# A change to a kernel

A Trainium2 kernel in raw Bass. Each change is traced through the code before it is run; then its result is given, and at the end why.

## The inputs

From the reference program:

~~~python
kernel_name = 'mk_recurrent_d4_jaxref_r8_efa8a8'
~~~

The reference program's inputs, by name, type and shape:

~~~text
L0_attn_x: float32 [2, 512, 256]
L0_attn_w_qkv: float32 [256, 6144]
L0_attn_w_o: float32 [2048, 256]
L0_ffn_gate_w: float32 [256, 8]
L0_ffn_w1: float32 [8, 256, 1024]
L0_ffn_b1: float32 [8, 1024]
L0_ffn_w2: float32 [8, 1024, 256]
L0_ffn_b2: float32 [8, 256]
L0_ffn_wd: float32 [8, 256, 32]
L0_ffn_wu: float32 [8, 32, 256]
L0_ffn_sw1: float32 [256, 1024]
L0_ffn_sb1: float32 [1024]
L0_ffn_sw2: float32 [1024, 256]
L0_ffn_sb2: float32 [256]
L0_ffn_swd: float32 [256, 32]
L0_ffn_swu: float32 [32, 256]
L1_attn_time_first: float32 [256]
L1_attn_time_mix_k: float32 [1, 1, 256]
L1_attn_time_mix_v: float32 [1, 1, 256]
L1_attn_time_mix_r: float32 [1, 1, 256]
L1_attn_xx: float32 [1, 1, 256]
L1_attn_aa: float32 [1, 1, 256]
L1_attn_bb: float32 [1, 1, 256]
L1_attn_pp: float32 [1, 1, 256]
L1_attn_w_key: float32 [256, 256]
L1_attn_w_value: float32 [256, 256]
L1_attn_w_rec: float32 [256, 256]
L1_attn_w_out: float32 [256, 256]
L1_ffn_weight: float32 [256, 256]
L1_ffn_scale_weight: float32 [256]
L1_ffn_bias: float32 [256]
L2_attn_w_qkv: float32 [256, 768]
L2_attn_w_dense: float32 [256, 256]
L2_ffn_Wg: float32 [8, 256, 256]
L2_ffn_Wu: float32 [8, 256, 256]
L2_ffn_Wd: float32 [8, 256, 256]
L2_ffn_Wr: float32 [256, 8]
L2_ffn_temperature: float32 [1]
L3_attn_wq: float32 [256, 256]
L3_attn_wk: float32 [256, 256]
L3_attn_wv: float32 [256, 256]
L3_attn_wo: float32 [256, 256]
L3_attn_lq1: float32 [32]
L3_attn_lk1: float32 [32]
L3_attn_lq2: float32 [32]
L3_attn_lk2: float32 [32]
L3_ffn_W1: float32 [1024, 256]
L3_ffn_W2: float32 [256, 1024]
L3_ffn_W3: float32 [1024, 256]
~~~

## The kernel

This version passes the check below. Parts that the changes do not touch are left out, as marked.

~~~python
from contextlib import ExitStack
import numpy as np
import concourse.bass as bass
from concourse import mybir
F32 = mybir.dt.float32
I32 = mybir.dt.int32
F32R = mybir.dt.float32r
ALU = mybir.AluOpType
ACT = mybir.ActivationFunctionType
AX = mybir.AxisListType
P = 128
B, S, D = 2, 512, 256
T = B * S
NT = T // P
DC = D // P
ST = S // P
LN_EPS = 1e-5
NH, DH = 16, 128
NE, CAP, FF, RANK = 8, 160, 1024, 32
NF = FF // P
SLOTS = 2 * CAP
# ... lines 22 to 32 left out
H3, G3 = 8, 16
# ... lines 34 to 37 left out
def constants():
# ... lines 39 to 53 left out
    c[:, C_SEL:C_SEL + 2] = (i[:, None] // G3) % 2 == np.arange(2)[None, :]
# ... lines 55 to 71 left out
def build(nc, a, out, layers=4):
    ctx = ExitStack()
    with ctx:
        def sem(name):
            return ctx.enter_context(nc.semaphore(name))
        def sb(name, shape, dt=F32):
            return ctx.enter_context(nc.sbuf_tensor(name, shape, dt))
        def twinned(name, shape):
# ... lines 80 to 86 stand in the diff
        s_tok = twinned("s_tok", [P, NT, D])
        g_tok = sb("g_tok", [P, NT, D])
        con = sb("con", [P, C_END])
        ones = sb("ones", [P, P])
        ones_r = sb("ones_r", [P, P])
        stats = sb("stats", [P, NT, 6])
        meanvar = sb("meanvar", [P, NT, 2])
# ... lines 94 to 97 left out
        arenaB = twinned("arenaB", [P, 16384])
        arenaC = twinned("arenaC", [P, 12800])
        arenaD = twinned("arenaD", [P, 2 * (WPACK + 2 * D)])
        small = twinned("small", [P, 1536])
        def part(arena, at, n, **kw):
            v = arena[:, at:at + n]
            return v.rearrange(kw.pop("r"), **kw) if "r" in kw else v
        vals = part(arenaB, 0, NH * T, r="p (h t) -> p h t", h=NH)
        wqkv = [part(arenaC, 768 * q, 768, r="p (c w) -> p c w", c=DC) for q in range(2)]
        wo = part(arenaC, 1536, NH * D, r="p (h d) -> p h d", h=NH)
        qT = [part(arenaC, 5632 + 1024 * q, T) for q in range(2)]
        kT = [part(arenaC, 7680 + 1024 * q, T) for q in range(2)]
        vT = [part(arenaC, 9728 + 1024 * q, T) for q in range(2)]
        acc = [part(arenaC, 11776 + S * b, S) for b in range(B)]
# ... lines 112 to 115 left out
        acc_hi = [part(arenaD, 5632 + S * b, S) for b in range(B)]
# ... lines 117 to 128 left out
        xe = [part(arenaC, 5632 + 768 * q, 768, r="p (s d) -> p s d", s=3) for q in range(2)]
        xeT = [part(arenaC, 640 * q, 640, r="p (c n) -> p c n", c=DC) for q in range(2)]
        hE = part(arenaC, 1280, NF * SLOTS, r="p (f n) -> p f n", f=NF)
        aE = arenaC[0:RANK, 3840:3840 + SLOTS]
        yE = [part(arenaC, 7168 + 768 * q, 768, r="p (s d) -> p s d", s=3) for q in range(2)]
        wexp_hi = [part(arenaC, 8704, 4096), part(arenaB, 0, 4096)]
# ... lines 135 to 137 left out
        hE_hi = part(arenaB, 4096, NF * SLOTS, r="p (f n) -> p f n", f=NF)
        xeT_lo = [part(arenaB, 6656 + 640 * q, 640, r="p (c n) -> p c n", c=DC) for q in range(2)]
        hS = part(arenaB, 0, NF * T, r="p (f t) -> p f t", f=NF)
        sw = part(arenaB, 8192, DC * FF + NF * D + DC * RANK + NF + D)
# ... lines 142 to 145 left out
        hS_hi = [part(arenaD, WPACK + 2 * D, NF * S, r="p (f t) -> p f t", f=NF), part(arenaC, 0, NF * S, r="p (f t) -> p f t", f=NF)]
        sb2 = sw[:, WPACK:WPACK + D]
        swu = arenaB[0:RANK, 12616:12616 + D]
        aS = arenaB[0:RANK, 12872:12872 + T]
        got = [part(arenaC, 8704 + NT * D * k, NT * D, r="p (t d) -> p t d", t=NT) for k in range(2)]
        gate = part(small, 0, DC * NE, r="p (c e) -> p c e", c=DC)
        gate_hi = part(small, 1440, DC * NE, r="p (c e) -> p c e", c=DC)
        lgT = arenaC[0:NE, 0:T]
# ... lines 154 to 157 left out
        before = part(small, 336, 128, r="p (t k e) -> p t k e", t=NT, k=2)
# ... lines 159 to 173 left out
        w_rwkv = part(arenaB, 13896, 4 * DC * D, r="p (i c o) -> p i c o", i=4, c=DC)
        w_lin = part(arenaC, 4160, DC * D, r="p (c o) -> p c o", c=DC)
        lin_scale, lin_bias = part(arenaC, 4672, D), part(arenaC, 4928, D)
        vec = part(small, 756, 16, r="p (i c) -> p i c", i=8)
        offs = part(small, 772, 6, r="p (i c) -> p i c", i=3)
        mixed = part(arenaB, 0, 3 * DC * T, r="p (i c t) -> p i c t", i=3, c=DC)
        kk, vv, rr = (part(arenaB, 6144 + 2048 * i, DC * T, r="p (c t) -> p c t", c=DC) for i in range(3))
        first = part(small, 780, 16, r="p (i c b) -> p i c b", i=4, c=DC)
        w_qkv2 = part(arenaC, 0, DC * (768 + E2), r="p (c n) -> p c n", c=DC)
        w_dense = part(arenaC, 1552, DC * D, r="p (c n) -> p c n", c=DC)
        w_qkv3 = part(arenaC, 2064, DC * 768, r="p (c n) -> p c n", c=DC)
        w_out3 = part(arenaD, 1536, DC * D, r="p (c n) -> p c n", c=DC)
        qkv2 = part(arenaB, 0, NT * 768, r="p (t n) -> p t n", t=NT)
        rot = part(arenaB, 6144, 1024, r="p (t h e) -> p t h e", t=4, h=H2)
        prod = part(arenaB, 7168, 1024, r="p (t h e) -> p t h e", t=4, h=H2)
        ctx_tok = part(arenaB, 8192, NT * D, r="p (t n) -> p t n", t=NT)
        ctxT = part(arenaB, 10240, DC * T, r="p (c t) -> p c t", c=DC)
        tree = part(arenaB, 12288, 1024)
        sc2 = part(arenaB, 13312, 256, r="p (s u m) -> p s u m", s=2, u=2)
        mx2 = part(arenaB, 13568, 128, r="p (s m) -> p s m", s=2)
        wexp2 = [part(arenaD, 1536 * q, 1536, r="p (i c n) -> p i c n", i=3, c=DC) for q in range(2)]
        w_qkv2_hi = part(arenaC, 10752, DC * (768 + E2), r="p (c n) -> p c n", c=DC)
        wexp2_hi = [m.rearrange("p (i c n) -> p i c n", i=3, c=DC)
                    for m in (arenaB[:, 13696:15232], xn[:, 0:6, :].rearrange("p t d -> p (t d)"))]
        gu_hi = [part(arenaC, 6208, DC * T, r="p (f t) -> p f t", f=DC), part(arenaD, 3072, DC * T, r="p (f t) -> p f t", f=DC)]
        gu = [part(arenaC, 8704 + 2048 * q, DC * T, r="p (f t) -> p f t", f=DC) for q in range(2)]
        gs = [part(arenaC, 5184 + 512 * q, S) for q in range(2)]
# ... lines 201 to 204 left out
        xlo3 = part(arenaC, 0, DC * T, r="p (c t) -> p c t", c=DC)
        w_qkv3_hi = part(arenaB, 0, DC * 768, r="p (c n) -> p c n", c=DC)
        w_gate3_hi = part(arenaB, 1536, DC * FF, r="p (c n) -> p c n", c=DC)
        w_up3_hi = part(arenaB, 3584, DC * FF, r="p (c n) -> p c n", c=DC)
        w_gate3 = part(arenaD, 3072, DC * FF, r="p (c n) -> p c n", c=DC)
        w_up3 = part(arenaD, 5120, DC * FF, r="p (c n) -> p c n", c=DC)
        w_down3 = part(arenaD, 7168, NF * D, r="p (f d) -> p f d", f=NF)
# ... lines 212 to 218 stand in the diff
        yT3 = part(arenaC, 0, DC * T, r="p (c t) -> p c t", c=DC)
        q3T = g_tok[:, :, :].rearrange("p a d -> p (a d)").rearrange("p (c t) -> p c t", c=DC)
        kz = [s_tok[:, :, :].rearrange("p a d -> p (a d)").rearrange("p (c t) -> p c t", c=DC),
              part(arenaB, 5632, DC * T, r="p (c t) -> p c t", c=DC)]
        hid3 = part(arenaB, 8192, NF * T, r="p (f t) -> p f t", f=NF)
        sq3 = part(arenaD, 0, 1024, r="p (q n) -> p q n", q=2)
# ... lines 225 to 228 left out
        lam = part(small, 1420, 8)
# ... lines 230 to 232 left out
        rows_d = nc.dram_tensor("rows", (NE * SLOTS, D), F32, kind="Internal").ap()
# ... lines 234 to 283 left out
        gate3_ready, up3_ready, silu3_done, hid3_done = sem("gate3_ready"), sem("up3_ready"), sem("silu3_done"), sem("hid3_done")
        sc3_ready, exp3_done, causal_done, av_ready, norm3_done = sem("sc3_ready"), sem("exp3_done"), sem("causal_done"), sem("av_ready"), sem("norm3_done")
# ... lines 286 to 290 left out
        XLO = [xlo, None, xlo, xlo3]
# ... lines 292 to 295 left out
        HID_BANKS = 4
# ... lines 297 to 300 left out
        block = ctx.enter_context(nc.Block())
        @block.sync
        def _(sp):
# ... lines 304 to 309 left out
            sp.dma_start(lam_in[:, :, :], a["lam"].to_broadcast([P, 128]).rearrange("p (i n) -> p i n", i=4)).then_inc(lam_in_s, 16)
# ... lines 311 to 313 left out
            sp.dma_start(slots_d.rearrange("(p n) d -> p n d", p=P),
                         arenaB[:, 0:NE * SLOTS // P * D].rearrange("p (n d) -> p n d", d=D)).then_inc(slots_zero, 16)
# ... lines 316 to 364 left out
            if layers > 1:
                sp.dma_start(w_rwkv, a["w_rwkv"].rearrange("p (i c o) -> p i c o", i=4, c=DC)).then_inc(w1_in, 16)
                sp.dma_start(part(arenaC, 4160, DC * D), a["w_lin"]).then_inc(wlin_in, 16)
                sp.dma_start(lin_scale, a["lin_scale"].to_broadcast([P, D])).then_inc(wlin_in, 16)
                sp.dma_start(lin_bias, a["lin_bias"].to_broadcast([P, D])).then_inc(wlin_in, 16)
            if layers > 2:
                sp.wait_ge(x_done, NT // 2)
                sp.dma_start(part(arenaD, 7168, NF * D), a["w_down3"]).then_inc(wff3_in, 16)
                sp.dma_start(part(arenaC, 0, 2064), a["w2"]).then_inc(w2_in, 16)
# ... lines 374 to 387 left out
                sp.dma_start(part(arenaC, 2064, 1536), a["w3"][:, 0:1536]).then_inc(w3_in, 16)
# ... lines 389 to 405 left out
        def _(pool):
            pool.memset(mhalf[:, :], -0.5).then_inc(filled, 1)
            pool.memset(ones[:, :], 1.0).then_inc(filled, 1)
            pool.memset(arenaB[:, 0:NE * SLOTS // P * D], 0.0).then_inc(filled, 1)
# ... lines 410 to 417 left out
            def rotary_attention():
                def heads(s0, which):
                    return qkv2[:, 4 * s0:4 * s0 + 4, which * D:(which + 1) * D]
                def table(at, half=None):
                    v = con[:, at:at + D]
# ... lines 423 to 429 left out
                for which in range(2):
                    v = heads(1, which)
# ... lines 432 to 434 left out
                    link(pool.tensor_tensor(v, v, r3, ALU.add))
                link(pool.memset(sc2[:, 0, 1, :], 4.0 * BLOCKED))
                for s0, u0 in ((0, 0), (1, 0), (1, 1)):
                    link(pool.tensor_tensor(p3, heads(s0, 0), heads(u0, 1), ALU.mult))
                    src = p3.rearrange("p t (h e) -> p (t h) e", h=H2)
                    for lv, w in enumerate((8, 4, 2, 1)):
# ... lines 441 to 443 left out
                        link(pool.tensor_tensor(dst, src[:, :, 0:w], src[:, :, w:2 * w], ALU.add))
# ... lines 445 to 447 left out
                for s0 in range(2):
# ... lines 449 to 452 left out
                    pool.tensor_tensor(ctx_tok[:, 4 * s0:4 * s0 + 4, :], r3, p3, ALU.add).then_inc(ctx_done, 1)
# ... lines 454 to 456 left out
            def split_qkv(h, q, turn):
                pool.wait_ge(wqkv_in[q], 16 * turn + 16)
                pool.tensor_tensor(r(wqkv_hi[q]), wqkv[q], ones[:, 0:1].unsqueeze(1).to_broadcast([P, DC, 3 * DH]), ALU.mult
# ... lines 460 to 462 left out
            def rest_k(h, q, b):
                sl = slice(b * S, (b + 1) * S)
                pool.wait_ge(kfull_done, 2 * h + b + 1)
                pool.tensor_tensor(r(klo[q][:, sl]), klo[q][:, sl], rounded(kT[q][:, sl]), ALU.subtract).then_inc(klo_done, 1)
            def split_sums(h, b):
                pool.wait_ge(acc_done, ACC0 + 8 * h + 4 * b + 4)
                pool.tensor_tensor(r(acc_hi[b]), acc[b], ones[:, 0:1].to_broadcast([P, S]), ALU.mult).then_inc(acc_rounded, 1)
                pool.wait_ge(acc_rounded, 2 * h + b + 1)
                pool.tensor_tensor(r(acc[b]), acc[b], rounded(acc_hi[b]), ALU.subtract).then_inc(acc_split, 1)
            def head(h, q, turn, first=False):
# ... lines 473 to 483 left out
            head(0, 0, 1, first=True)
            with pool.Fori(0, NH // 2 - 2) as pair:
                head(2 * pair + 1, 1, pair + 1)
                head(2 * pair + 2, 0, pair + 2)
            head(NH - 3, 1, NH // 2 - 1)
# ... lines 489 to 521 left out
            def split_flat(n, v, hi):
                pool.tensor_tensor(r(hi), v, ones[:, 0:1].to_broadcast([P, v.shape[1]]), ALU.mult).then_inc(wq_rounded, 1)
                pool.wait_ge(wq_rounded, n)
                pool.tensor_tensor(r(v), v, rounded(hi), ALU.subtract).then_inc(wq_split, 1)
            if layers > 2:
                pool.wait_ge(w2_in, 16)
                split_flat(1, part(arenaC, 0, DC * (768 + E2)), part(arenaC, 10752, DC * (768 + E2)))
                pool.wait_ge(had_copied, 4)
                for stage, (src, dst) in enumerate([(had_b, w_down3), (w_down3, had_b), (had_b, w_down3)]):
                    step = 1 << stage
                    v = [m.rearrange("p (u two w) d -> p u two (w d)", two=2, w=step) for m in (src, dst)]
                    pool.tensor_tensor(v[1][:, :, 0], v[0][:, :, 0], v[0][:, :, 1], ALU.add).then_inc(had_done, 1)
# ... lines 534 to 537 left out
            if layers > 3:
                pool.wait_ge(w3_in, 32)
                split_flat(2, part(arenaC, 2064, DC * 768), part(arenaB, 0, DC * 768))
                for i in (1, 0):
                    if i == 0:
                        rsqrt(3)
                    for n in range(2):
                        pool.wait_ge(ff3_rounded, 4 * (1 - i) + 2 * n + 2)
                        v, h = part(arenaD, 3072 + 2048 * i + 1024 * n, 1024), part(arenaB, 1536 + 2048 * i + 1024 * n, 1024)
                        pool.tensor_tensor(r(v), v, rounded(h), ALU.subtract).then_inc(ff3_split, 1)
                for t in range(NT):
                    pool.wait_ge(qkv_done, 2 * NT + 2 * t + 2)
                    if t >= 2:
                        pool.wait_ge(ms_done, t - 1)
                    pool.tensor_tensor(sq3[:, t % 2, :], qk3[:, t, :], qk3[:, t, :], ALU.mult).then_inc(sq_done, 1)
                pool.wait_ge(rms_done, 1)
# ... lines 554 to 562 stand in the diff
        def _(pe):
            def turn_xn(layer):
                pe.wait_ge(con_in, 16)
                for t in range(NT):
                    pe.wait_ge(xn_done, NT * layer + t + 1)
                    for c in range(DC):
                        o = bank[t // 2][:, (t % 2) * 256 + c * P:(t % 2) * 256 + (c + 1) * P]
                        mm = pe.transpose(o, xn[:, t, c * P:(c + 1) * P], ident)
                    mm.then_inc(turn_ready, 1)
# ... lines 572 to 577 left out
            def logits_rows():
                pe.wait_ge(gate_split, 1)
                for b in range(B):
                    for c in range(DC):
                        lhs, rhs = [m[:, c, :] for m in (gate_hi, gate)], [m[:, c, b * S:(b + 1) * S] for m in (xnT, xlo)]
                        product(pe, bank[b][0:NE, :], lhs, rhs, c == 0, False)
                        mm = pe.matmul(bank[b][0:NE, :], r(lhs[1]), r(rhs[1]), start=False, stop=c == DC - 1)
                    mm.then_inc(lgT_ready, 1)
            def logits_turn():
                pe.wait_ge(lgT_done, 2)
                for t in range(NT):
                    mm = pe.transpose(bank[2][:, t * NE:(t + 1) * NE], lgT[:, t * P:(t + 1) * P], ident[0:NE, 0:NE])
                mm.then_inc(logits_ready, 1)
            def places():
                pe.wait_ge(oh_done, 1)
                pe.matmul(bank[7][:, 0:128], con[:, C_TRI:C_TRI + P], oh.rearrange("p t k e -> p (t k e)"), start=True, stop=False)
                pe.matmul(bank[7][:, 0:128], ones[:, :], before.rearrange("p t k e -> p (t k e)"), start=False, stop=True
                          ).then_inc(place_ready, 1)
            PROJ = [(0, 0), (1, 0), (0, 1), (1, 1), (2, 0), (2, 1)]
            def project_tile(h, q, n, first=False):
# ... lines 598 to 604 left out
                for c in range(DC):
                    mm = product(pe, bank[n % 3][:, :], [m[q][:, c, w * DH:(w + 1) * DH] for m in (wqkv_hi, wqkv)],
                                 [m[:, c, b * S:(b + 1) * S] for m in (xnT, xlo)], c == 0, c == DC - 1)
                mm.then_inc(proj_ready, 1)
            def score(h, q, n):
                b = n // ST
                if n % ST == 0:
# ... lines 612 to 616 left out
            def colsum(h, b, whole=False):
                pe.wait_ge(vals_done, 2 * h + b + 1)
                if whole:
                    pe.wait_ge(acc_done, ACC0 + 8 * h + 4 * b + 4)
                    pe.matmul(bank[7][:, :], ones[:, :], acc[b], start=True, stop=True).then_inc(colsum_ready, 1)
# ... lines 622 to 625 left out
            def head(h, q, first=False, last=False):
# ... lines 627 to 647 left out
            head(0, 0, first=True)
            with pe.Fori(0, NH // 2 - 1) as pair:
                head(2 * pair + 1, 1)
                head(2 * pair + 2, 0)
            head(NH - 1, 1, last=True)
# ... lines 653 to 655 left out
            for t in range(NT):
# ... lines 657 to 660 left out
                for h in range(NH):
# ... lines 662 to 664 left out
                    mm = pe.matmul(bank[t // 2][:, (t % 2) * D:(t % 2 + 1) * D], vals[:, h, t * P:(t + 1) * P], wo[:, h, :],
                                   start=(h == 0), stop=(h == NH - 1))
                mm.then_inc(s_ready, 1)
            pe.wait_ge(s_done, NT // 2)
            def turn(e, pair, q):
                pe.wait_ge(xe_in[q], 32 * pair + 32)
                pe.wait_ge(xeT_done, 2 * e + 2)
                for c in range(DC):
                    for s, rows in enumerate(SROWS):
                        mm = pe.transpose(bank[c][:, s * P:s * P + rows], xe[q][0:rows, s, c * P:(c + 1) * P],
                                          ident[0:rows, 0:rows])
                    mm.then_inc(xeT_ready, 1)
            def hidden(e, q):
                pe.wait_ge(w_split, 4 * e + 2)
                pe.wait_ge(xeT_done, TURN0 + 2 * e + 2)
                for n in range(NF + 1):
# ... lines 681 to 685 left out
                    for c in range(DC):
                        w = [m[q][:, c, f * P:(f + 1) * P] if n else v[q][:, c, :] for m, v in ((w1_hi, wd_hi), (w1, wd))]
                        mm = product(pe, bank[2 + n % HID_BANKS][0:P if n else RANK, 0:SLOTS], w,
                                     [m[q][:, c, :] for m in (xeT, xeT_lo)], c == 0, c == DC - 1)
                    mm.then_inc(hid_ready, 1)
            def rows_of(e, turn, q):
                pe.wait_ge(w2exp0_in[q], 48 * turn + 48)
                for s, rows in enumerate(SROWS):
# ... lines 694 to 703 left out
                    mm = pe.matmul(o, aE[:, s * P:s * P + rows], wu[q], start=False, stop=True)
                    if s:
                        mm.then_inc(y_ready, 1)
# ... lines 707 to 719 left out
            for b in range(B):
                for f in range(NF + 1):
# ... lines 722 to 724 left out
                    for c in range(DC):
                        w = [m[:, c, f * P:(f + 1) * P] if f < NF else v[:, c, :] for m, v in ((sw1_hi, swd_hi), (sw1, swd))]
                        mm = product(pe, bank[n % 4][0:P if f < NF else RANK, :], w, [m[:, c, b * S:(b + 1) * S] for m in (xnT, xlo)],
                                     c == 0, c == DC - 1)
                    mm.then_inc(shid_ready, 1)
            pe.wait_ge(shid_done, B * (NF + 1))
# ... lines 731 to 733 left out
            for t in range(NT):
                b = t // ST
                o = bank[4 + t // 2][:, (t % 2) * D:(t % 2 + 1) * D]
                for f in range(NF):
                    if t % ST == 0:
                        pe.wait_ge(hS_split, NF * b + f + 1)
                    product(pe, o, [hS_hi[b][:, f, t % ST * P:(t % ST + 1) * P], hS[:, f, t * P:(t + 1) * P]],
                            [m[:, f, :] for m in (sw2_hi, sw2)], f == 0, False)
                pe.matmul(o, aS[:, t * P:(t + 1) * P], swu, start=False, stop=True).then_inc(sh_ready, 1)
            def token_major(lhs, w, first_bank, free, ready):
                for t in range(NT):
                    if free and t % 2 == 0:
                        free(t // 2)
                    for c in range(DC):
                        mm = pe.matmul(bank[first_bank + t // 2][:, (t % 2) * D:(t % 2 + 1) * D], lhs[:, c, t * P:(t + 1) * P],
                                       w[:, c, :], start=(c == 0), stop=(c == DC - 1))
                    mm.then_inc(ready, 1)
            def qkv_rows(w, w_hi, layer):
                for t in range(NT):
# ... lines 753 to 758 left out
                    for o, w0, n in ((bank[b0][:, :], 0, 512), (bank[b0 + 1][:, 0:n1], 512, n1)):
                        for c in range(DC):
                            mm = product(pe, o, [m[:, c, t * P:(t + 1) * P] for m in (xnT, XLO[layer])],
                                         [m[:, c, w0:w0 + n] for m in (w_hi, w)], c == 0, c == DC - 1)
                    mm.then_inc(qkv_ready, 1)
            if layers > 1:
# ... lines 765 to 767 left out
                for i in (0, 2, 1):
                    for b in range(B):
                        pe.wait_ge(mix_done, B * (0, 2, 1)[i] + b + 1)
                        for o in range(DC):
                            if n >= 4:
                                pe.wait_ge(kr_done, n - 3)
                            for c in range(DC):
                                mm = pe.matmul(bank[4 + n % 4][:, :], w_rwkv[:, i, c, o * P:(o + 1) * P],
                                               mixed[:, i, c, b * S:(b + 1) * S], start=(c == 0), stop=(c == DC - 1))
                            mm.then_inc(kvr_ready, 1)
# ... lines 778 to 789 left out
            if layers > 2:
# ... lines 791 to 794 left out
                def gate_up(e, q):
                    pe.wait_ge(gateup_split, e + 1)
                    for n in range(4):
                        f, b = n // 2, n % 2
                        for i, (rdy, done) in enumerate(((gate_ready, silu2_done), (up_ready, gu_done))):
                            pe.wait_ge(done, 4 * e + n + 1)
                            for c in range(DC):
                                mm = product(pe, bank[2 * i + n % 2][:, :], [m[q][:, i, c, f * P:(f + 1) * P] for m in (wexp2_hi, wexp2)],
                                             [m[:, c, b * S:(b + 1) * S] for m in (xnT, xlo)], c == 0, c == DC - 1)
                            mm.then_inc(rdy, 1)
                def down(e, q):
                    pe.wait_ge(gu_split, 4 * e + 4)
                    pe.wait_ge(down_split, e + 1)
                    for t in range(NT):
                        if t % 2 == 0:
                            pe.wait_ge(e2_done, 8 * e + t + 2)
                        for f in range(DC):
                            mm = product(pe, bank[4 + t // 2][:, (t % 2) * D:(t % 2 + 1) * D], [m[q][:, f, t * P:(t + 1) * P] for m in (gu_hi, gu)],
                                         [m[q][:, 2, f, :] for m in (wexp2_hi, wexp2)], f == 0, f == DC - 1)
                        mm.then_inc(e2_ready, 1)
# ... lines 815 to 823 left out
                for t in range(NT):
                    for c in range(DC):
                        mm = pe.transpose(bank[t // 2][:, (t % 2) * 256 + c * P:(t % 2) * 256 + (c + 1) * P],
                                          ctx_tok[:, t, c * P:(c + 1) * P], ident)
                    mm.then_inc(ctxT_ready, 1)
# ... lines 829 to 831 left out
            if layers > 3:
# ... lines 833 to 836 left out
                def turn_qk(t):
# ... lines 838 to 841 left out
                    for j in range(4):
                        mm = pe.transpose(bank[4 + t % 4][:, j * P:(j + 1) * P], qk3[:, t, j * P:(j + 1) * P], ident)
                    mm.then_inc(qkT_ready, 1)
                pe.wait_ge(ff3_split, 4)
                for n in range(2 * NF):
                    f, b = n // 2, n % 2
                    for i, (w, rdy, done) in enumerate((((w_gate3_hi, w_gate3), gate3_ready, silu3_done),
# ... lines 849 to 851 left out
                        for c in range(DC):
                            mm = product(pe, bank[2 * i + n % 2][:, :], [m[:, c, f * P:(f + 1) * P] for m in w],
                                         [m[:, c, b * S:(b + 1) * S] for m in (xnT, xlo3)], c == 0, c == DC - 1)
                        mm.then_inc(rdy, 1)
                    if n >= 6 and n % 2 == 0 and (n - 6) // 2 < 5:
                        turn_qk((n - 6) // 2)
                for t in range(5, NT):
                    turn_qk(t)
                pe.wait_ge(qT_done, NT)
# ... lines 861 to 893 stand in the diff
                    for f in range(NF):
                        mm = pe.matmul(bank[t // 2][:, (t % 2) * D:(t % 2 + 1) * D], hid3[:, f, t * P:(t + 1) * P], w_down3[:, f, :],
# ... lines 896 to 902 stand in the diff
            link = Link(dve, dve_link)
            dve.sem_inc(vals_done, VALS0)
            dve.sem_inc(y_done, Y0)
            dve.sem_inc(acc_done, ACC0)
            def residual(layer, i):
                sl = slice(2 * i, 2 * i + 2)
                pair = [m[:, sl, :].rearrange("p a d -> p (a d)") for m in (x, s_tok, g_tok)]
# ... lines 910 to 922 left out
                dve.tensor_tensor(pair[0], pair[0], g, ALU.add).then_inc(x_done, 1)
                dve.wait_ge(x_done, NT // 2 * layer + i + 1)
            def statistics(layer, i):
# ... lines 926 to 931 left out
                sl = slice(2 * i, 2 * i + 2)
                dve.tensor_scalar(veps[:, sl], meanvar[:, sl, 1], LN_EPS, None, ALU.add).then_inc(ln_var, 1)
# ... lines 934 to 958 left out
            def rest_q(h, q, b):
                dve.wait_ge(q_done, 2 * h + b + 1)
                sl = slice(b * S, (b + 1) * S)
                dve.scalar_tensor_tensor(r(qlo[q][:, sl]), bank[2 if b else 0][:, :], DH ** -0.5, rounded(qT[q][:, sl]),
                                         ALU.mult, ALU.subtract).then_inc(qlo_done, 1)
            for b in range(B):
# ... lines 965 to 969 left out
            def invert(h, n):
                dve.wait_ge(exp_done, EXP0 + 8 * h + n + 1)
                dve.reciprocal(rowinv[:, n % 4:n % 4 + 1], rowsum[:, n % 4:n % 4 + 1]).then_inc(inv_done, 1)
            def accumulate(h, n):
                inv = rowinv[:, n % 4:n % 4 + 1]
                dve.wait_ge(inv_done, 8 * h + n + 1)
                if n % ST == 0:
                    ins = dve.tensor_scalar(acc[n // ST], prob[n % 4], inv, None, ALU.mult)
                else:
                    dve.wait_ge(acc_done, ACC0 + 8 * h + n)
                    ins = dve.scalar_tensor_tensor(acc[n // ST], prob[n % 4], inv, acc[n // ST], ALU.mult, ALU.add)
# ... lines 981 to 987 left out
            def head(h, q, first=False, last=False):
# ... lines 989 to 1004 left out
            head(0, 0, first=True)
            with dve.Fori(0, NH // 2 - 1) as pair:
                head(2 * pair + 1, 1)
                head(2 * pair + 2, 0)
            head(NH - 1, 1, last=True)
# ... lines 1010 to 1026 left out
            link(dve.scalar_tensor_tensor(lg, oh[:, :, 0, :], OUT_OF_REACH, lg, ALU.mult, ALU.add))
# ... lines 1028 to 1030 left out
            for t in range(1, NT):
                if t == 1:
                    link(dve.tensor_copy(before[:, 1, :, :], oh[:, 0, :, :]))
                else:
                    link(dve.tensor_tensor(before[:, t, :, :], before[:, t - 1, :, :], oh[:, t - 1, :, :], ALU.add))
# ... lines 1036 to 1045 left out
            dve.tensor_scalar(put_at[:, :, :], slot, NO_SLOT, None, ALU.add).then_inc(at_done, 1)
            link(dve.tensor_scalar(pos, pos, CAP - 1.0, None, ALU.min))
            dve.tensor_tensor(get_at[:, :, :], base, pos, ALU.add).then_inc(at_done, 1)
# ... lines 1049 to 1061 left out
            def expert(e, q, pair, last=False):
# ... lines 1063 to 1074 left out
                dve.tensor_tensor(yE[q][:, 0:2, :], bank[6][:, :].rearrange("p (s d) -> p s d", s=2),
                                  b2[q].unsqueeze(1).to_broadcast([P, 2, D]), ALU.add).then_inc(y_done, 1)
                dve.wait_ge(y_ready, 2 * e + 2)
                dve.tensor_tensor(yE[q][0:SROWS[2], 2, :], y_bank(2), b2[q][0:SROWS[2], :], ALU.add).then_inc(y_done, 1)
# ... lines 1079 to 1100 left out
            for i in range(NT // 2):
                dve.wait_ge(sh_ready, 2 * i + 2)
                dve.scalar_tensor_tensor(s_tok[:, 2 * i:2 * i + 2, :], bank[4 + i][:, :].rearrange("p (t d) -> p t d", t=2), 0.2,
                                         got[0][:, 2 * i:2 * i + 2, :], ALU.mult, ALU.add).then_inc(ffn_done, 1)
# ... lines 1105 to 1147 left out
            if layers > 1:
# ... lines 1149 to 1173 left out
                for b in range(B):
# ... lines 1175 to 1181 left out
                    link(dve.tensor_tensor(f[3], f[3], kk[:, :, b * S:b * S + 1], ALU.add))
                    link(dve.reciprocal(mixed[:, 0, :, sl], kk[:, :, sl]))
                    dve.reciprocal(mixed[:, 0, :, b * S:b * S + 1], f[3]).then_inc(inv1_done, 1)
                for b in range(B):
                    sl = slice(b * S, (b + 1) * S)
# ... lines 1187 to 1191 left out
                    link(dve.tensor_tensor(n0, n0, first[:, 2, :, b:b + 1], ALU.add))
# ... lines 1193 to 1196 left out
                for i in range(NT // 2):
                    dve.wait_ge(g_ready, 2 * i + 2)
                    dve.tensor_tensor(g_tok[:, 2 * i:2 * i + 2, :], bank[i][:, :].rearrange("p (t d) -> p t d", t=2),
                                      lin_bias.unsqueeze(1).to_broadcast([P, 2, D]), ALU.add).then_inc(ffn_done, 1)
                between(1)
            if layers > 2:
# ... lines 1203 to 1230 left out
                def add_expert(e, q, last=False):
                    for t in range(NT):
                        dve.wait_ge(e2_ready, 8 * e + 2 * (t // 2) + 2)
                        w = gw[:, t, e:e + 1] if isinstance(e, int) else gw[:, t, bass.ds(e, 1)]
                        dve.scalar_tensor_tensor(g_tok[:, t, :], bank[4 + t // 2][:, (t % 2) * D:(t % 2 + 1) * D], w,
                                                 g_tok[:, t, :], ALU.mult, ALU.add).then_inc(e2_done, 1)
# ... lines 1237 to 1259 left out
                def divide():
                    dve.wait_ge(sexp_done, 1)
                    link(dve.tensor_tensor(mx2, sc2[:, :, 0, :], sc2[:, :, 1, :], ALU.add))
                    link(dve.reciprocal(mx2, mx2))
# ... lines 1264 to 1277 left out
            if layers > 3:
                dve.wait_ge(lam_in_s, 16)
                for i in range(2):
                    link(dve.tensor_tensor(lam_in[:, 2 * i, :], lam_in[:, 2 * i, :], lam_in[:, 2 * i + 1, :], ALU.mult))
                    dve.tensor_reduce(lam[:, i:i + 1], lam_in[:, 2 * i, :], AX.X, ALU.add).then_inc(lam_sum, 1)
                dve.wait_ge(lam_exp, 1)
                link(dve.tensor_tensor(lam[:, 2:3], lam[:, 1:2], lam[:, 0:1], ALU.subtract))
                link(dve.tensor_scalar(lam[:, 2:3], lam[:, 2:3], LAMBDA_INIT, None, ALU.subtract))
                mean, root = (m[:, :, :].rearrange("p t g -> p (t g)") for m in (rms, rmsr))
                def newton():
# ... lines 1288 to 1290 left out
                    link(dve.tensor_scalar(step3, step3, -0.5, 1.5, ALU.mult, ALU.add))
                    dve.tensor_tensor(root, root, step3, ALU.mult).then_inc(rms_done, 1)
                def keys3(t):
                    dve.wait_ge(qT_done, t + 1)
                    dve.wait_ge(qkT_ready, t + 1)
                    for j in range(2):
                        dve.tensor_scalar(kz[j][:, :, t * P:(t + 1) * P], bank[4 + t % 4][:, 256:512].rearrange("p (c n) -> p c n", c=DC),
                                          con[:, C_SEL + j:C_SEL + j + 1], None, ALU.mult).then_inc(kz_done, 1)
                for t in range(NT):
                    dve.wait_ge(sq_done, t + 1)
                    dve.tensor_reduce(rms[:, t, :], sq3[:, t % 2, :].rearrange("p (g e) -> p g e", e=G3), AX.X, ALU.add).then_inc(ms_done, 1)
                dve.wait_ge(ms_done, NT)
                link(dve.tensor_scalar(mean, mean, 1.0 / G3, RMS_EPS, ALU.mult, ALU.add))
                dve.reciprocal(root, mean).then_inc(inverse_done, 1)
                for n in range(2 * NF):
                    f, b = n // 2, n % 2
                    dve.wait_ge(up3_ready, n + 1)
                    dve.wait_ge(silu3_done, n + 1)
                    dve.tensor_tensor(hid3[:, f, b * S:(b + 1) * S], bank[2 + n % 2][:, :], gs3[n % 2], ALU.mult).then_inc(hid3_done, 1)
                    if n == 1:
                        newton()
                    if n >= 7 and n % 2 == 1 and (n - 7) // 2 < 5:
# ... lines 1313 to 1334 stand in the diff
                                      ).then_inc(ffn_done, 1)
                between(3)
        @block.scalar
        def _(act):
            act.sem_inc(exp_done, EXP0)
            act.sem_inc(xeT_done, TURN0)
            def turned(layer):
# ... lines 1342 to 1355 left out
            def exponent(h, n):
                r = n % 4
                act.wait_ge(max_done, 8 * h + n + 1)
                act.activation(prob[r], prob[r], ACT.Exp, bias=negmax[:, r:r + 1],
                               accum_out=rowsum[:, r:r + 1]).then_inc(exp_done, 1)
            def head(h, q, first=False, last=False):
# ... lines 1362 to 1377 left out
            act.copy(ones_r[:, :].bitcast(F32R), ones[:, :]).then_inc(ones_rounded, 1)
            for b in range(B):
# ... lines 1380 to 1385 left out
            head(0, 0, first=True)
            with act.Fori(0, NH // 2 - 1) as pair:
                head(2 * pair + 1, 1)
                head(2 * pair + 2, 0)
            head(NH - 1, 1, last=True)
            act.wait_ge(lg_shift, 1)
            act.activation(ex, ex, ACT.Exp).then_inc(ex_done, 1)
            act.wait_ge(lg_shift, 2)
            act.activation(gap, gap, ACT.Exp).then_inc(ex_done, 1)
# ... lines 1395 to 1439 left out
            for b in range(B):
# ... lines 1441 to 1457 left out
            if layers > 1:
                turned(1)
                act.wait_ge(vec_in, 32)
                def act_exponentials():
                    for b in range(B):
                        act.wait_ge(low_done, b + 1)
                        act.activation(kk[:, :, b * S:(b + 1) * S], kk[:, :, b * S:(b + 1) * S], ACT.Exp).then_inc(e_done, 1)
                        act.activation(first[:, 1, :, b:b + 1], first[:, 1, :, b:b + 1], ACT.Exp).then_inc(e_done, 1)
                for i in (0, 2):
                    if i:
                        act_exponentials()
                    for b in range(B):
# ... lines 1470 to 1483 left out
            def qkv_copy(layer, first=0, end=NT):
                for t in range(first, end):
                    act.wait_ge(qkv_ready, NT * (layer - 2) + t + 1)
                    b0 = QKV_BANK[t % 3]
                    qk, v = (qkv2[:, t, 0:512], qkv2[:, t, 512:768]) if layer == 2 else (qk3[:, t, :], v3[:, t, :])
# ... lines 1489 to 1492 left out
            if layers > 2:
# ... lines 1494 to 1505 left out
                act.activation(gw, dist, ACT.Exp, scale=-1.0 / 0.1).then_inc(gexp_done, 1)
                act.activation(fb, dist, ACT.Exp, scale=-1.0 / 0.3).then_inc(gexp_done, 1)
# ... lines 1508 to 1529 left out
                act.activation(sc2, sc2, ACT.Exp).then_inc(sexp_done, 1)
# ... lines 1531 to 1536 left out
                if layers > 3:
                    act.wait_ge(w3_in, 32)
                    act.wait_ge(ctx_done, 2)
                    for n in range(4):
                        act.copy(r(part(arenaB, 3584 + 512 * n, 512)), part(arenaD, 5120 + 512 * n, 512)).then_inc(ff3_rounded, 1)
# ... lines 1542 to 1546 left out
            if layers > 3:
                turned(3)
                act.wait_ge(wgate3_in, 16)
                for n in range(4):
                    act.copy(r(part(arenaB, 1536 + 512 * n, 512)), part(arenaD, 3072 + 512 * n, 512)).then_inc(ff3_rounded, 1)
                act.wait_ge(lam_sum, 2)
                act.activation(lam[:, 0:2], lam[:, 0:2], ACT.Exp).then_inc(lam_exp, 1)
                qkv_copy(3)
                def queries3(t):
                    act.wait_ge(qkT_ready, t + 1)
                    act.copy(q3T[:, :, t * P:(t + 1) * P], bank[4 + t % 4][:, 0:256].rearrange("p (c n) -> p c n", c=DC)
                             ).then_inc(qT_done, 1)
                for n in range(2 * NF):
                    act.wait_ge(gate3_ready, n + 1)
                    if n >= 2:
                        act.wait_ge(hid3_done, n - 1)
                    act.activation(gs3[n % 2], bank[n % 2][:, :], ACT.Silu).then_inc(silu3_done, 1)
                    if n == 1:
                        act.wait_ge(inverse_done, 1)
                        act.activation(rmsr[:, :, :], rmsr[:, :, :], ACT.Sqrt).then_inc(root_done, 1)
                    if n >= 7 and n % 2 == 1 and (n - 7) // 2 < 5:
# ... lines 1568 to 1580 stand in the diff
    return np.ascontiguousarray(w.reshape(k // P, P, n).transpose(1, 0, 2).reshape(P, -1))
def layout(i):
    f = {k: np.asarray(v) for k, v in i.items()}
    w = f["L0_attn_w_qkv"].reshape(DC, P, 3, NH, DH).transpose(3, 1, 0, 2, 4)
    d = {
        "x": f["L0_attn_x"].reshape(T, D),
        "con": constants(),
# ... lines 1588 to 1605 left out
        "lam": np.concatenate([f[f"L3_attn_{k}"] for k in ("lq1", "lk1", "lq2", "lk2")]).reshape(1, 128),
# ... lines 1607 to 1616 left out
def kernel(**inputs):
# ... lines 1618 to 1627 left out
    return r.results[0]["out_x"].reshape(B, S, D)
~~~

## The check

Each version is built for the chip and then run in the instruction-level simulator with its race detector on. The run must end, and the outputs must be finite and agree with the reference within bounds. A version can fail by a data race, a semaphore race, a deadlock, NaN or inf, wrong values, a read of memory that it has not written, or a refusal by the build. The simulator fills memory that was never written with NaN and refuses most reads of bytes that still belong to an earlier tile.

## Change 1, to the kernel above

~~~diff
--- before.py
+++ after.py
@@ -80,7 +80,8 @@
             with nc.sbuf_tensor(name + "_rounded", shape, F32) as second:
                 TWIN[name] = second
             return sb(name, shape)
-        bank = [ctx.enter_context(nc.psum_tensor(f"bank{i}", [P, 512], F32)) for i in range(8)]
+        pairs = [ctx.enter_context(nc.psum_tensor(f"banks{i}", [P, 1024], F32)) for i in range(4)]
+        bank = [pairs[i // 2][:, 512 * (i % 2):512 * (i % 2) + 512] for i in range(8)]
         x = sb("x", [P, NT, D])
         xn = twinned("xn", [P, NT, D])
         xnT = twinned("xnT", [P, DC, T])
@@ -212,7 +213,12 @@
         had_b = part(arenaC, 6208, NF * D, r="p (f d) -> p f d", f=NF)
         qk3 = part(arenaC, 4096, NT * 512, r="p (t n) -> p t n", t=NT)
         v3 = part(arenaC, 8192, NT * D, r="p (t n) -> p t n", t=NT)
-        prob3 = part(arenaC, 4096, 4096, r="p (q h n) -> p q h n", q=2, h=4)
+        prob3 = part(arenaC, 4096, 4096, r="p (q h n) -> p q h n", q=4, h=4)
+        UNITS3 = [(g, h, kt) for g in range(8) for h in range(2) for kt in range(2 * h + 2)]
+        DIAGONAL3 = [n for n, (g, h, kt) in enumerate(UNITS3) if kt >= 2 * h]
+        def queries_of(u):
+            g, h, kt = UNITS3[u]
+            return max(256 * h, P * kt), 256 * (h + 1)
         y3 = part(arenaC, 10240, 1024, r="p (i n) -> p i n", i=2)
         zinv = part(arenaC, 11264, 512)
         gs3 = [part(arenaC, 11776 + 512 * q, S) for q in range(2)]
@@ -554,9 +560,9 @@
                 for t in range(NT):
                     v = qk3[:, t, :].rearrange("p (g e) -> p g e", e=G3)
                     pool.tensor_tensor(v, v, rmsr[:, t, :].unsqueeze(2).to_broadcast([P, 32, G3]), ALU.mult).then_inc(qk_done, 1)
-                for u in range(32):
-                    pool.wait_ge(exp3_done, 4 * u + 4)
-                    d = prob3[:, u % 2, :, 0:P]
+                for u in DIAGONAL3:
+                    pool.wait_ge(exp3_done, u + 1)
+                    d = prob3[:, u % 4, :, 0:P]
                     pool.tensor_tensor(d, d, con[:, C_CAUSAL:C_CAUSAL + P].unsqueeze(1).to_broadcast([P, 4, P]), ALU.mult
                                        ).then_inc(causal_done, 1)
         @block.tensor
@@ -861,33 +867,40 @@
                 pe.wait_ge(kz_done, 2 * NT)
                 pe.wait_ge(silu3_done, 2 * NF)
                 pe.wait_ge(hid3_done, 2 * NF)
-                def unit(u):
-                    return u // 16, u // 8 % 2, u // 4 % 2, u % 4
                 def scores3(u):
-                    b, c, j, kt = unit(u)
+                    g, h, kt = UNITS3[u]
+                    b, c, j = g // 4, g // 2 % 2, g % 2
+                    q0, q1 = queries_of(u)
+                    if u >= 3:
+                        pe.wait_ge(exp3_done, u - 2)
                     for hh in range(4):
                         rows = slice(32 * hh, 32 * hh + 32)
-                        if u:
-                            pe.wait_ge(exp3_done, 4 * u - 3 + hh)
-                        pe.matmul(bank[hh][:, 0:S - kt * P], kz[j][rows, c, b * S + kt * P:b * S + (kt + 1) * P],
-                                  q3T[rows, c, b * S + kt * P:(b + 1) * S], start=True, stop=True,
-                                  tile_position=(32 * hh, 0)).then_inc(sc3_ready, 1)
+                        mm = pe.matmul(pairs[u % 3][:, 256 * hh:256 * hh + q1 - q0], kz[j][rows, c, b * S + kt * P:b * S + (kt + 1) * P],
+                                       q3T[rows, c, b * S + q0:b * S + q1], start=True, stop=True, tile_position=(32 * hh, 0))
+                    mm.then_inc(sc3_ready, 1)
                 def mix3(u):
-                    b, c, j, kt = unit(u)
-                    pe.wait_ge(causal_done, u + 1)
-                    if kt == 0 and u >= 8:
-                        pe.wait_ge(norm3_done, u // 4 - 1)
-                    for o, which in ((bank[4 + j], 0), (bank[6 + j], 1)):
+                    g, h, kt = UNITS3[u]
+                    b, c, m = g // 4, g // 2 % 2, 2 * g + h
+                    q0, q1 = queries_of(u)
+                    if u in DIAGONAL3:
+                        pe.wait_ge(causal_done, DIAGONAL3.index(u) + 1)
+                    else:
+                        pe.wait_ge(exp3_done, u + 1)
+                    if kt == 0 and m >= 2:
+                        pe.wait_ge(norm3_done, m - 1)
+                    for which in range(2):
                         for hh in range(4):
                             head = 4 * c + hh
                             w = ones[:, 0:32] if which else v3[:, ST * b + kt, 32 * head:32 * head + 32]
-                            mm = pe.matmul(o[32 * hh:32 * hh + 32, kt * P:S], w, prob3[:, u % 2, hh, 0:S - kt * P],
-                                           start=(kt == 0), stop=(kt == ST - 1), tile_position=(0, 32 * hh))
+                            mm = pe.matmul(bank[6 + m % 2][32 * hh:32 * hh + 32, 256 * which + q0 - 256 * h:256 * which + 256],
+                                           w, prob3[:, u % 4, hh, 0:q1 - q0],
+                                           start=(kt == 0 and which == 0), stop=(kt == 2 * h + 1), tile_position=(0, 32 * hh))
                     mm.then_inc(av_ready, 1)
                 scores3(0)
-                for u in range(32):
-                    if u < 31:
-                        scores3(u + 1)
+                scores3(1)
+                for u in range(len(UNITS3)):
+                    if u + 2 < len(UNITS3):
+                        scores3(u + 2)
                     mix3(u)
                 pe.wait_ge(had_done, 6)
                 for t in range(NT):
@@ -896,7 +909,7 @@
                                        start=(f == 0), stop=(f == NF - 1))
                     mm.then_inc(g3_ready, 1)
                 pe.wait_ge(wout3_in, 16)
-                pe.wait_ge(norm3_done, 8)
+                pe.wait_ge(norm3_done, 16)
                 token_major(yT3, w_out3, 4, None, s_ready)
         @block.vector
         def _(dve):
@@ -1313,22 +1326,23 @@
                         keys3((n - 7) // 2)
                 for t in range(5, NT):
                     keys3(t)
-                def normalise(b, c, j):
-                    i = 4 * b + 2 * c + j
-                    dve.wait_ge(av_ready, 4 * i + 4)
-                    if i:
-                        dve.wait_ge(norm3_done, i)
-                    link(dve.reciprocal(zinv, bank[6 + j][:, :]))
+                def normalise(g, h):
+                    b, c, j, m = g // 4, g // 2 % 2, g % 2, 2 * g + h
+                    o = bank[6 + m % 2]
+                    part_of = slice(256 * h, 256 * h + 256)
+                    dve.wait_ge(av_ready, [n for n, u in enumerate(UNITS3) if u[0:2] == (g, h)][-1] + 1)
+                    if m:
+                        dve.wait_ge(norm3_done, m)
+                    link(dve.reciprocal(zinv[:, 0:256], o[:, 256:512]))
                     if j == 0:
-                        dve.tensor_tensor(y3[:, 0, :], bank[4][:, :], zinv, ALU.mult).then_inc(norm3_done, 1)
+                        dve.tensor_tensor(y3[:, 0, part_of], o[:, 0:256], zinv[:, 0:256], ALU.mult).then_inc(norm3_done, 1)
                     else:
-                        link(dve.tensor_tensor(y3[:, 1, :], bank[5][:, :], zinv, ALU.mult))
-                        dve.scalar_tensor_tensor(yT3[:, c, b * S:(b + 1) * S], y3[:, 1, :], lam[:, 2:3], y3[:, 0, :],
-                                                 ALU.mult, ALU.add).then_inc(norm3_done, 1)
-                for b in range(B):
-                    for c in range(DC):
-                        normalise(b, c, 0)
-                        normalise(b, c, 1)
+                        link(dve.tensor_tensor(y3[:, 1, part_of], o[:, 0:256], zinv[:, 0:256], ALU.mult))
+                        dve.scalar_tensor_tensor(yT3[:, c, b * S + 256 * h:b * S + 256 * h + 256], y3[:, 1, part_of], lam[:, 2:3],
+                                                 y3[:, 0, part_of], ALU.mult, ALU.add).then_inc(norm3_done, 1)
+                for g in range(8):
+                    for h in range(2):
+                        normalise(g, h)
                 for i in range(NT // 2):
                     dve.wait_ge(g3_ready, 2 * i + 2)
                     dve.tensor_scalar(g_tok[:, 2 * i:2 * i + 2, :].rearrange("p a d -> p (a d)"), bank[i][:, :], FF ** -0.5, None, ALU.mult
@@ -1568,13 +1582,13 @@
                         queries3((n - 7) // 2)
                 for t in range(5, NT):
                     queries3(t)
-                for u in range(32):
-                    w = S - u % 4 * P
-                    for hh in range(4):
-                        act.wait_ge(sc3_ready, 4 * u + hh + 1)
-                        if u >= 2 and hh == 0:
-                            act.wait_ge(av_ready, u - 1)
-                        act.activation(prob3[:, u % 2, hh, 0:w], bank[hh][:, 0:w], ACT.Exp, scale=G3 ** -0.5).then_inc(exp3_done, 1)
+                for u in range(len(UNITS3)):
+                    q0, q1 = queries_of(u)
+                    act.wait_ge(sc3_ready, u + 1)
+                    if u >= 4:
+                        act.wait_ge(av_ready, u - 3)
+                    act.activation(prob3[:, u % 4, :, 0:q1 - q0], pairs[u % 3][:, :].rearrange("p (h n) -> p h n", h=4)[:, :, 0:q1 - q0],
+                                   ACT.Exp, scale=G3 ** -0.5).then_inc(exp3_done, 1)
                 gate_silu(3)
 def _rows(w):
     k, n = w.shape
~~~

### Trace

1. The hunks, in order.
- Allocation: eight [P,512] tensors become four [P,1024] `pairs`, with `bank[i]` a half of one.
- Layout: `prob3` goes from 2 slots to q=4, h=4, n=256. `UNITS3`, `DIAGONAL3` and `queries_of` are new.
- Pool: the causal multiply runs over `DIAGONAL3` and waits on `exp3_done` at u+1.
- PE: `scores3` writes `pairs[u % 3]` with one `sc3_ready` per unit. `mix3` writes `bank[6 + m % 2]`, values in columns 0:256 and sums in 256:512.
- PE tail: `norm3_done` is awaited at 16.
- DVE: `normalise(g, h)` runs sixteen times on half-width pieces.
- ACT: one Exp per unit covers all four heads and increments `exp3_done` once.

2. Space and shapes. Four PSUM tensors of 1024 fp32 are 4 KiB each, 16 KiB in all, which is the whole PSUM partition as before. `bank[5]` is `pairs[2][:, 512:1024]`, exactly one bank if the tensors are laid out in order. `prob3` takes 4*4*256 = 4096 elements, the old size. A matmul output at 256*hh with width at most 256 stays inside one 2 KiB bank: hh=0,1 in the first, hh=2,3 in the second.

3. Unit list by hand. For each g, h=0 gives kt 0,1 and h=1 gives kt 0..3, so 6 units per g, 48 in all, 32 of them diagonal. Queries: (h0,kt0) 0:256; (h0,kt1) 128:256; (h1,kt0), (h1,kt1) and (h1,kt2) 256:512; (h1,kt3) 384:512. Is any unmasked unit in need of masking? For h=1, kt=0 and 1 hold keys 0..255 against queries from 256, so none. In diagonal units q0 equals P*kt, so the first 128 columns are the triangle, as `prob3[:, u % 4, :, 0:P]` assumes. The arithmetic holds.

4. ACT and `prob3`. Unit 0 waits for `sc3_ready` 1. Unit 4 waits for `av_ready` 1, so mix 0 has finished with slot 0. Unit 47 waits for `av_ready` 44, mix 43, slot 3. Pool's mask of the old tenant is ordered too, because mix waits on `causal_done` at its index plus 1. Non-diagonal mix waits on `exp3_done` at u+1. The Exp input spans two banks with shape [P,4,w]; the Trainium skill, in Advanced Engine Details, says one instruction may read multiple PSUM banks on TRN2. This closes.

5. Score reuse against ACT. `pe.wait_ge(exp3_done, u - 2)` for u=3 asks for 1: Exp 0 has read pair 0. For u=47 it asks for 45: Exp 44 has read pair 2. `sc3_ready` rides on the hh=3 matmul only; the Trainium skill's TensorE page says MATMULs complete in program order, so one increment covers four. This closes for PE against ACT.

6. The four matmuls among themselves. The new line is `pairs[u % 3][:, 256 * hh:256 * hh + q1 - q0]` with `tile_position=(32 * hh, 0)`, and `rows = slice(32 * hh, 32 * hh + 32)`. At u=0, hh=0 uses row tile 0 and writes bank 0, columns 0:256, all 128 partitions. hh=1 uses row tile 32 and writes bank 0, columns 256:512, all 128 partitions. No wait stands between them. hh=2 and hh=3 do the same on bank 1. Before, each row tile wrote `bank[hh]`, a bank of its own.
Does PE program order make this safe? The Trainium skill's PSUM page says different row tiles cannot access the same PSUM bank at the same time, that software must synchronise them, and that row tiles writing one bank × quadrant raise the collision even within TensorE. Its TensorE page has matmuls on different row groups overlapping with starts about 4 ns apart, so ordered start and completion do not stop the overlap. Disjoint columns do not help, because the rule is by bank and quadrant. The two writes cover all four quadrants of one bank, 256 columns each. The condition is met from the first unit.

7. The `start=True` flags in the same place. hh=1's start clears bits over bank 0, not data, and hh=0 accumulates nothing later. The bits alone would do no harm; the concurrent access remains.

8. `mix3` by contrast. Its tiles are `(0, 32 * hh)`, column tiles, and outputs lie in rows 32hh..32hh+31, different quadrants of one bank, which the PSUM page allows. At kt=0, which=0 starts and clears its quadrant's whole bank; which=1 then finds columns 256:512 clear and overwrites. At kt=0 q0 equals 256*h, so both halves are fully initialised. By the written bits alone, later kt accumulate, the last into columns 128:256 of each half. No start comes after which=1 of the same m. The written bits are right.

9. DVE. `normalise` for (0,0) waits for `av_ready` 2, for (0,1) 6, for (7,1) 48. `mix3` with m=2, kt=0 waits for `norm3_done` 1, and m=15 for 14: the previous tenant of the bank was read. `y3[:, 0, part_of]` is written at m=4k+h and read at m=4k+2+h, each behind `dve.wait_ge(norm3_done, m)`. `zinv[:, 0:256]` is reused behind that wait, and its readers sit behind `link`. PE writes the other of banks 6 and 7 while DVE reads. This closes.

10. Progress. At loop u, `scores3(u+2)` needs Exp u-1, which needs mix u-5, already issued. mix u needs Exp u, and perhaps Pool, both fed by scores issued earlier. `norm3_done` m-1 depends on units of m-2. No cycle.

11. Edges. Banks 4 to 7 were used by `turn_qk`; `qT_done` NT and `kz_done` 2*NT precede the scores. Banks 0 to 3 have `silu3_done` and `hid3_done` in front. Afterwards `g3_ready` matmuls write banks 0..3 once mix 47 has waited on the last mask, which followed Exp 47. `token_major` at banks 4..7 waits for 16 normalisations. These close.

12. Weighing. Slots, masks, written bits and cross-engine counts all hold. The one fault found is step 6: two unsynchronised row tiles write one PSUM bank in every unit, from the first score on. The remaining doubt is whether the check models overlap inside TensorE. If it does, the failure is a PSUM bank conflict, reported before any value is compared. The forecast is a bank conflict.

Verdict before the run: it fails with a data race (chance of passing: 34 in 100).

### Result

The version failed with a data race.

~~~text
PsumBankConflict: PSUM bank conflict (core 0): PE WRITE(banks0) and the earlier PE WRITE(banks0) both use PSUM bank 0, partitions 0-31, and nothing orders them: the earlier instruction is PE instruction #3905 and engine PE is only synchronized with PE instructions through #3904. PSUM collision: two Tensor Engine matmuls from different row tiles (stationary operands at SBUF partitions 0 and 32, tiling mode 32x128) write the same PSUM bank quadrant (partitions 0-127 and 0-127) without ordering. The PE array runs different row tiles of one tiling mode concurrently; on trn2 this is NRT error 1004 (PSUM_COLLISION) at 4 or more fp32 columns per matmul and silently wrong sums at 1-2 columns.
Prior Instruction I-3753 :  PE Matmult wait:S[hid3_done]>=16 out=[dt.float32@banks0_set:[[1024, 128], [1, 256]]] in=[dt.float32@g_tok_set:[[2048, 32], [1, 256]], dt.float32@s_tok_set:[[2048, 32], [1, 128]]] start_tensor_calc=True stop_tensor_calc=True tile_size=(32, 128) tile_position=(0, 0) 
Current Instruction I-3754 :  PE Matmult out=[dt.float32@banks0_set+256:[[1024, 128], [1, 256]]] in=[dt.float32@g_tok_set+65536:[[2048, 32], [1, 256]], dt.float32@s_tok_set+65536:[[2048, 32], [1, 128]]] start_tensor_calc=True stop_tensor_calc=True tile_size=(32, 128) tile_position=(32, 0) 
~~~

## Why change 1 failed

Another version passed the same check. Against the failing version (the hunks that bear on the fault; 3 others are left out):

~~~diff
--- before.py
+++ after.py
@@ -871,37 +873,44 @@
                     g, h, kt = UNITS3[u]
                     b, c, j = g // 4, g // 2 % 2, g % 2
                     q0, q1 = queries_of(u)
-                    if u >= 3:
-                        pe.wait_ge(exp3_done, u - 2)
+                    if u:
+                        pe.wait_ge(exp3_done, 2 * u - 1)
                     for hh in range(4):
                         rows = slice(32 * hh, 32 * hh + 32)
-                        mm = pe.matmul(pairs[u % 3][:, 256 * hh:256 * hh + q1 - q0], kz[j][rows, c, b * S + kt * P:b * S + (kt + 1) * P],
+                        mm = pe.matmul(pairs[(2 * u + hh // 2) % 3][:, 512 * (hh % 2):512 * (hh % 2) + q1 - q0],
+                                       kz[j][rows, c, b * S + kt * P:b * S + (kt + 1) * P],
                                        q3T[rows, c, b * S + q0:b * S + q1], start=True, stop=True, tile_position=(32 * hh, 0))
-                    mm.then_inc(sc3_ready, 1)
-                def mix3(u):
+                        mm.then_inc(sc3_ready, 1)
+                def mix3(m, u, which):
                     g, h, kt = UNITS3[u]
-                    b, c, m = g // 4, g // 2 % 2, 2 * g + h
+                    b, c = g // 4, g // 2 % 2
                     q0, q1 = queries_of(u)
+                    for hh in range(4):
+                        head = 4 * c + hh
+                        w = ones[:, 0:32] if which else v3[:, ST * b + kt, 32 * head:32 * head + 32]
+                        mm = pe.matmul(bank[6 + m % 2][32 * hh:32 * hh + 32, 256 * which + q0 - 256 * h:256 * which + 256],
+                                       w, prob3[u % 8][:, hh, 0:q1 - q0],
+                                       start=(kt == 0), stop=(kt == 2 * h + 1), tile_position=(0, 32 * hh))
+                    return mm
+                def values3(u):
+                    g, h, kt = UNITS3[u]
+                    m = 2 * g + h
                     if u in DIAGONAL3:
                         pe.wait_ge(causal_done, DIAGONAL3.index(u) + 1)
                     else:
-                        pe.wait_ge(exp3_done, u + 1)
+                        pe.wait_ge(exp3_done, 2 * u + 2)
                     if kt == 0 and m >= 2:
                         pe.wait_ge(norm3_done, m - 1)
-                    for which in range(2):
-                        for hh in range(4):
-                            head = 4 * c + hh
-                            w = ones[:, 0:32] if which else v3[:, ST * b + kt, 32 * head:32 * head + 32]
-                            mm = pe.matmul(bank[6 + m % 2][32 * hh:32 * hh + 32, 256 * which + q0 - 256 * h:256 * which + 256],
-                                           w, prob3[:, u % 4, hh, 0:q1 - q0],
-                                           start=(kt == 0 and which == 0), stop=(kt == 2 * h + 1), tile_position=(0, 32 * hh))
-                    mm.then_inc(av_ready, 1)
-                scores3(0)
-                scores3(1)
-                for u in range(len(UNITS3)):
-                    if u + 2 < len(UNITS3):
-                        scores3(u + 2)
-                    mix3(u)
+                    mix3(m, u, 0)
+                    if u == GROUPS3[m][-1]:
+                        for v in GROUPS3[m]:
+                            mm = mix3(m, v, 1)
+                        mm.then_inc(av_ready, 1)
+                for u in range(len(UNITS3) + LAG3):
+                    if u < len(UNITS3):
+                        scores3(u)
+                    if u >= LAG3:
+                        values3(u - LAG3)
                 pe.wait_ge(had_done, 6)
                 for t in range(NT):
                     for f in range(NF):
@@ -1584,11 +1593,13 @@
                     queries3(t)
                 for u in range(len(UNITS3)):
                     q0, q1 = queries_of(u)
-                    act.wait_ge(sc3_ready, u + 1)
-                    if u >= 4:
-                        act.wait_ge(av_ready, u - 3)
-                    act.activation(prob3[:, u % 4, :, 0:q1 - q0], pairs[u % 3][:, :].rearrange("p (h n) -> p h n", h=4)[:, :, 0:q1 - q0],
-                                   ACT.Exp, scale=G3 ** -0.5).then_inc(exp3_done, 1)
+                    if u >= 8:
+                        act.wait_ge(av_ready, [m for m, units in enumerate(GROUPS3) if u - 8 in units][0] + 1)
+                    for i in range(2):
+                        act.wait_ge(sc3_ready, 4 * u + 2 * i + 2)
+                        v = pairs[(2 * u + i) % 3][:, :].rearrange("p (h n) -> p h n", h=2)
+                        act.activation(prob3[u % 8][:, 2 * i:2 * i + 2, 0:q1 - q0], v[:, :, 0:q1 - q0], ACT.Exp, scale=G3 ** -0.5
+                                       ).then_inc(exp3_done, 1)
                 gate_silu(3)
 def _rows(w):
     k, n = w.shape
~~~

Rule, from the message and the Trainium skill's PSUM page: different row tiles of one tiling mode may not write one PSUM bank quadrant at once, and software must order them.

`scores3` gives head hh the row tile `tile_position=(32 * hh, 0)` but writes `pairs[u % 3][:, 256 * hh:256 * hh + q1 - q0]`. A bank holds 512 fp32, so heads 0 and 1 share bank 0. At u=0 the pair is I-3753 at `banks0_set` and I-3754 at `banks0_set+256`, row tiles 0 and 32, each 256 columns on 128 partitions. The second has no wait, and the only `sc3_ready` increment follows the fourth matmul. Disjoint columns do not separate them.

The kernel before the change wrote `bank[hh]`, one bank per row tile.

The repair writes `pairs[(2 * u + hh // 2) % 3][:, 512 * (hh % 2):512 * (hh % 2) + q1 - q0]`, four different banks per unit. `pe.wait_ge(exp3_done, 2 * u - 1)` covers reuse: pair 2u+1 last held index 2u-2, whose Exp is number 2u-1. `act` reads the new layout in two halves. This cures the overlap.

A chip is harmed too: at 4 or more columns page and message give error 1004. Not run on a chip.

The trace in hindsight. Step 6 decided it: same bank, row tiles 0 and 32, no wait between, all four quadrants, from the first unit. The message names exactly that pair.

Recounted: 48 units with 32 diagonal; unit 47's Exp waits for `av_ready` 44 (mix 43, slot 3); score 47 waits for Exp 44, pair 2; `normalise` waits 2, 6 and 48; `norm3_done` waits 1 and 14.

Step 12's doubt whether the check models overlap inside the tensor engine is settled: it does. The run stopped there, so steps 4, 5 and 8 to 10 and the last edges of step 11 (the `g3_ready` matmuls and `token_major`) were not exercised in that version. Step 6 rested on no left-out line.

To carry over. When row-tiled matmuls are repacked into wider PSUM tensors, work out the bank of each row tile's output: concurrent row tiles of one tiling mode that write the same quadrants need different banks, a wait or an explicit drain, because disjoint columns of one bank quadrant still collide.
